# A change to a kernel

A Trainium2 kernel in raw Bass. Each change is traced through the code before it is run; then its result is given, and at the end why.

## The inputs

From the reference program:

~~~python
kernel_name = 'mk_gnn_resnorm_d4_gnn_r32_5e09a2'
~~~

The reference program's inputs, by name, type and shape:

~~~text
x: float32 [3125, 128]
src: int32 [50000]
dst: int32 [50000]
edge_attr_128: float32 [50000, 128]
L0_gnn_u: float32 [1, 64]
L0_gnn_W1a: float32 [256, 256]
L0_gnn_b1a: float32 [256]
L0_gnn_W1b: float32 [256, 256]
L0_gnn_b1b: float32 [256]
L0_gnn_W2a: float32 [384, 256]
L0_gnn_b2a: float32 [256]
L0_gnn_W2b: float32 [256, 128]
L0_gnn_b2b: float32 [128]
L1_gnn_W1: float32 [128, 128]
L1_gnn_att_src1: float32 [4, 32]
L1_gnn_att_dst1: float32 [4, 32]
L1_gnn_b1: float32 [128]
L1_gnn_W2: float32 [128, 128]
L1_gnn_att_src2: float32 [1, 128]
L1_gnn_att_dst2: float32 [1, 128]
L1_gnn_b2: float32 [128]
L2_gnn_Ws0: float32 [128, 256]
L2_gnn_Wn0: float32 [128, 256]
L2_gnn_b0: float32 [256]
L2_gnn_Ws1: float32 [256, 256]
L2_gnn_Wn1: float32 [256, 256]
L2_gnn_b1: float32 [256]
L2_gnn_Ws2: float32 [256, 128]
L2_gnn_Wn2: float32 [256, 128]
L2_gnn_b2: float32 [128]
L3_gnn_mlp_w: float32 [128, 128]
L3_gnn_mlp_b: float32 [128]
L3_gnn_scale: float32 [128]
~~~

## The kernel

This version passes the check below. Parts that the changes do not touch are left out, as marked.

~~~python
from contextlib import ExitStack
import concourse.bass as bass
from concourse import mybir
F32 = mybir.dt.float32
BF16 = mybir.dt.bfloat16
I32 = mybir.dt.int32
ALU = mybir.AluOpType
ACT = mybir.ActivationFunctionType
AX_X = mybir.AxisListType.X
P = 128
N_NODES, N_EDGES, D = 3125, 50000, 128
NB = -(-N_EDGES // P)
NT = 26
NODES = NT * P
S = NB + NT - 1
G = 4
UNROLL = 4
NG = S // G
CH = 98
NCH = 4
BCH = S // 4
# ... lines 22 to 28 stand in the diff
NEG = -1.0e30
EPS = 1e-5
HEADS = 4
assert NG % UNROLL == 0 and UNROLL % 2 == 0 and S % (2 * G) == 0 and NCH * CH >= NB and NCOL * COLS == NODES and S <= 512 and NT * P > N_NODES + 1
assert all(n > LAG + 1 and NB + RING_FIRST[k] <= 16 * n * G for k, n in RING_GROUPS.items())
WEIGHTS = {"W1a": (2, 256), "W1bT": (2, 256), "W2a": (3, 256), "W2b": (2, 128), "gW1": (1, 128), "gW2": (1, 128),
# ... lines 35 to 39 left out
    at, out = 0, {}
# ... lines 41 to 46 left out
PASSES = ["mlp", "gat1", "gat2", "sage0", "sage1", "sage2", "pool"]
ROW = {"mlp": 256, "gat1": D + HEADS, "gat2": D + 1, "sage0": 128, "sage1": 256, "sage2": 128, "pool": 128}
SUMS = {"mlp": 2 * P + 1, "gat1": D + 2 * HEADS, "gat2": D + 2, "sage0": P, "sage1": 2 * P, "sage2": P, "pool": 2 * D}
GAT = {"gat1": (0, HEADS), "gat2": (1, 1)}
BATCH = 8
NK = NG // BATCH
STEPS = BATCH * G
GAT_RING = 3 * STEPS
GAT_RING_AT = NT * (D + 2 * HEADS)
WEIGH, ADD, MARK = BATCH + 4, BATCH + 6, 6
# ... lines 57 to 65 left out
NPACK = -(-NT // 4)
# ... lines 67 to 81 left out
RING_COUNT = ring_counts()
def program(nc, edges_i, src_blocks, ea_blocks, x_rows, xT_in, wpack, rpack, out):
    with ExitStack() as ctx:
# ... lines 85 to 92 left out
        ps = ctx.enter_context(nc.psum_tensor("ps", [P, 8, 512], F32))
        big = sb("big", [P, 6, NODES])
        x_sb = sb("x_sb", [P, NT, D])
        xT = sb("xT", [P, NODES])
# ... lines 97 to 100 left out
        ident = sb("ident", [P, P])
        ones = sb("ones", [P, P])
# ... lines 103 to 109 left out
        tile_i = sb("tile_i", [1, S], I32)
        block_i = sb("block_i", [1, S], I32)
        slot_i = {"mlp": sb("slot_mlp", [1, S], I32), "sage": sb("slot_sage", [1, S], I32)}
# ... lines 113 to 126 left out
        onehot = sb("onehot", [P, 2, G, P])
        ea_sb = sb("ea_sb", [P, 2, G, P])
        s_run = sb("s_run", [P, 2, G * P])
        w_run = sb("w_run", [P, 2, G * P])
        flat = big[:, :, :].rearrange("p a n -> p (a n)")
        def part_of_big(at, n):
            return flat[:, at:at + n]
        def groups_in(tile, first=0):
            words = tile.rearrange("p g f -> p (g f)") if len(tile.shape) == 3 else tile
            return [words[:, at:at + G * P].rearrange("p (g e) -> p g e", g=G) for at in range(first, words.shape[1], G * P)]
# ... lines 137 to 143 stand in the diff
            return onehots_of(k)[g % len(onehots_of(k))]
        lo = 3 * NODES
        MLP_RING = lo - RING_FIRST["mlp"] * ROW["mlp"]
        halves = [run[:, :, :].rearrange("p b n -> p (b n)").rearrange("p (g f) -> p g f", g=G) for run in (s_run, w_run)]
        elus = h_sb[:, :, :].rearrange("p t f -> p (t f)")[:, 0:2 * G * 257].rearrange("p (b g f) -> p b g f", b=2, g=G)
# ... lines 149 to 158 left out
        rel_T = part_of_big(GAT_RING_AT + GAT_RING * ROW["gat1"], 512).bitcast(BF16).rearrange("p (b n) -> p b n", b=2)
        assert GAT_RING_AT + GAT_RING * ROW["gat1"] + 512 <= 6 * NODES
        y_words = y_sb[:, :, :].rearrange("p t f -> p (t f)")
        weighted = y_words[:, 0:1088].rearrange("p (b g f) -> p b g f", b=2, g=G)
        logits = y_words[:, 1088:1216]
# ... lines 164 to 166 left out
        weights_T = y_words[:, 1856:2112].rearrange("p (k e) -> p k e", k=2)
        masks = y_words[:, 2112:2368].bitcast(BF16).rearrange("p (b k e) -> p b k e", b=2, k=2)
        carries = y_words[0:HEADS, 2368:2368 + 2 * (STEPS + 2)]
        carries_spread = y_words[0:HEADS, 2496:2752]
        row_ends = y_words[:, 2752:2768]
        row_inits = y_words[:, 2768:2770]
        any_ends = y_words[0:HEADS, 2772:2772 + 2 * STEPS]
        step_of_row, head_of_row = chain[:, 0:STEPS], chain[:, 32:32 + HEADS]
# ... lines 175 to 210 left out
        def weight(name, c, m0=0, m=None):
            n = WEIGHTS[name][1]
            at = W_AT[name] + c * n + m0
            return w_sb[:, at:at + (n - m0 if m is None else m)]
# ... lines 215 to 255 left out
        ring_filled = [sem(f"ring_filled{q}") for q in range(max(RING_GROUPS.values()))]
# ... lines 257 to 261 left out
        onehot_ready, summed, accumulated = sem("onehot_ready"), sem("summed"), sem("accumulated")
        ea_loaded = [sem("ea_loaded0"), sem("ea_loaded1")]
# ... lines 264 to 267 left out
        squares_ready, term_done, rel_ready, taken = (
            sem("squares_ready"), sem("term_done"), sem("rel_ready"), sem("taken"))
        batch_gathered = [sem(f"batch_gathered{q}") for q in range(3)]
        masks_loaded = [sem("masks_loaded0"), sem("masks_loaded1")]
        terms_joined, logits_ready, logits_turned = sem("terms_joined"), sem("logits_ready"), sem("logits_turned")
        ends_ready, ends_turned = sem("ends_ready"), sem("ends_turned")
        carries_ready, carry_scaled, carries_turned = sem("carries_ready"), sem("carry_scaled"), sem("carries_turned")
        below_max_ready, weights_ready, weights_turned, weighed = (
            sem("below_max_ready"), sem("weights_ready"), sem("weights_turned"), sem("weighed"))
# ... lines 277 to 279 left out
        def has(g, back=0):
            return not isinstance(g, int) or 0 <= g - back < NG
        def early(x, n):
            return isinstance(x, int) and x < n
        def slots(eng, slot, tail, head=2, tiles_of=None, ways=2):
            head = -(-head // UNROLL) * UNROLL
            def tiles(g, groups):
                if not tiles_of or not has(g, tiles_of[1]):
                    return [()] * groups
                values = step_values(tiles_of[0], tile_i, g - tiles_of[1], NT - 1, groups)
                return [(values[u * G:(u + 1) * G],) for u in range(groups)]
            for g in range(head):
                slot(g, g % ways, *tiles(g, 1)[0])
            with eng.Fori(head // UNROLL, NG // UNROLL) as i:
                values = tiles(i * UNROLL, UNROLL)
                for u in range(UNROLL):
                    slot(i * UNROLL + u, u % ways, *values[u])
            for g in range(NG, NG + tail):
                slot(g, g % ways, *tiles(g, 1)[0])
        def half(g, b):
            return g // 2 if isinstance(g, int) else (g - b) // 2
        def step_values(eng_type, ints, g, top, groups=1):
            return nc.values_load_multi_w_load_instructions(
                ints[0:1, bass.ds(g * G, groups * G)], engines=(eng_type,), min_val=0, max_val=top,
                skip_runtime_bounds_check_because="the merge path, counted on the chip, stays in the grid")[1]
        def step_ints(eng_type, ints, g, top):
            return nc.values_load_multi_w_load_instructions(
                ints[0:1, g * G:(g + 1) * G], engines=(eng_type,), min_val=0, max_val=top,
                skip_runtime_bounds_check_because="the merge path, counted on the chip, stays in the grid")[1]
        def pre(b):
            return ps[:, 2 * b:2 * b + 2, :].rearrange("p a n -> p (a n)").rearrange("p (g f) -> p g f", g=G)
        def sums_bank(g, j, width):
            return ps[:, 4 + 2 * (g % 2) + j // 2, (j % 2) * 256:(j % 2) * 256 + width]
        base = {k: NG * n for n, k in enumerate(PASSES)}
# ... lines 314 to 318 left out
        def sums_before(k):
            return G * NG * sum(p in SUMMED_ON_DVE for p in PASSES[:PASSES.index(k)])
        block = ctx.enter_context(nc.Block())
        @block.sync
        def _(sp):
# ... lines 324 to 356 left out
            def attention_rows(k):
# ... lines 358 to 360 left out
                for g in range(NG):
# ... lines 362 to 369 left out
                    if g >= 2:
                        sp.wait_ge(rel_ready, n * NG + g - 1)
# ... lines 372 to 393 left out
            for u, tiles in enumerate(packs(4)):
                sp.wait_ge(x_ready, 3 * NPACK + u + 1)
# ... lines 396 to 401 left out
        def _(pool):
            pool.iota(iota_i[:, :], pattern=[[1, S]], base=0, channel_multiplier=0).then_inc(iotas_ready, 1)
            pool.iota(part_i[:, :], pattern=[[0, 1]], base=0, channel_multiplier=1).then_inc(iotas_ready, 1)
            pool.wait_ge(src_ready, 1)
            def gather_pass(k, *freed):
                to, loaded = [rows[:, 0], rows[:, 1]], gathered
                pool.wait_ge(table_written, 16 * TABLE_PARTS * (PASSES.index(k) + 1))
                for g in range(NG):
# ... lines 410 to 412 left out
                    for j in range(G):
                        step = g * G + j
                        pool.indirect_dma_start(
                            to[g % 2][:, j, 0:ROW[k]], None, table[k],
                            bass.IndirectOffsetOnAxis(src_idx[:, step:step + 1], 0)).then_inc(loaded[g % 2], 16)
            def gather_blocks(k, freed, at, lag):
                ring, n = ring_of(k), RING_GROUPS[k]
                pool.wait_ge(table_written, 16 * TABLE_PARTS * (PASSES.index(k) + 1))
                for j in range(NBG):
                    if j >= n:
                        pool.wait_ge(freed, at + j - n + lag)
                    for block in range(j * G, min((j + 1) * G, NB)):
                        if k == "mlp" and block == n * G - RING_FIRST[k]:
                            pool.wait_ge(slots_ready, 1)
                        pool.indirect_dma_start(
                            ring[:, (block + RING_FIRST[k]) % (n * G), :], None, table[k],
                            bass.IndirectOffsetOnAxis(src_block[:, block:block + 1], 0))\
                            .then_inc(ring_filled[j % n], 16)
            def gather_steps(k):
# ... lines 432 to 434 left out
                for g in range(NG):
                    if g >= GAT_RING // G:
                        pool.wait_ge(weighed, n * NG + g - GAT_RING // G + 1)
                    for step in range(g * G, (g + 1) * G):
                        pool.indirect_dma_start(
                            ring[:, step % GAT_RING, :], None, table[k],
                            bass.IndirectOffsetOnAxis(src_idx[:, step:step + 1], 0))\
                            .then_inc(batch_gathered[g // BATCH % 3], 16)
# ... lines 443 to 451 left out
        def _(pe):
# ... lines 453 to 466 left out
            def row_products(name, per, width, terms, bias, wait_for=None):
                for u, tiles in enumerate(packs(per)):
# ... lines 469 to 471 left out
                    for i, t in enumerate(tiles):
                        to = bank[:, i * width:(i + 1) * width]
# ... lines 474 to 524 left out
            for k in range(2):
                pe.matmul(bank[0:1, 0:256], weight("b1b", 0, k, 1), weight("W2a", 1 + k), start=(k == 0), stop=False)
            pe.wait_ge(read_by["dve"], fills_read(FIRST_FILL["Wc"] + 2, "dve"))
            for m in range(2):
                mm = pe.matmul(bank[0:1, 0:256], neg_one[:, :], Wc[:, m, :], start=False, stop=(m == 1))
            mm.then_inc(fill_done, 1)
            pe.wait_ge(att_built, 1)
            pe.matmul(fill("att", 0)[:, 0:2 * HEADS], weight("gW1T", 0), att_block[:, :], start=True, stop=True)\
# ... lines 533 to 560 stand in the diff
                for u, tiles in enumerate(packs(4)):
                    bank = fill("mT", 7 * m + u)
                    for i, t in enumerate(tiles):
                        mm = pe.transpose(bank[:, i * P:(i + 1) * P], mean[:, t, m * P:(m + 1) * P], ident[:, :])
# ... lines 565 to 575 left out
            def wait_for_hidden(tiles):
                pe.wait_ge(hid0_ready, 2 * -(-(tiles[-1] + 1) * P // COLS))
            row_products("out0", 4, D, [(big[:, 0, :], weight("W2b", 0)), (big[:, 1, :], weight("W2b", 1))], None,
                         wait_for_hidden)
            turn_rows("x1T", lambda t: x_sb[:, t, :], x_ready)
            pe.wait_ge(read_by["act"], fills_read(FIRST_FILL["h1"], "act"))
            row_products("h1", 3, D + 2 * HEADS, [(xT, gcat["gat1"][:, :])], None)
            def attention_pass(k):
# ... lines 584 to 604 stand in the diff
                    pe.wait_ge(ends_ready, batch_at + x + 1)
                    for i in range(4):
                        mm = pe.matmul(ps[0:heads, 1, P + i * STEPS:P + (i + 1) * STEPS],
                                       row_ends[0:R, i * heads:(i + 1) * heads], step_of_row[0:R, :],
                                       start=True, stop=True)
                    mm.then_inc(ends_turned, 1)
                def turn_carries(x):
                    pe.wait_ge(carries_ready, batch_at + x + 1)
                    for i in range(2):
# ... lines 614 to 620 stand in the diff
                    mm.then_inc(carries_turned, 1)
# ... lines 622 to 650 stand in the diff
                    pe.wait_ge(gathered[b], 16 * G * (loads_before(k) + half(x, b) + 1))
                    pe.wait_ge(ea_loaded[b], 16 * G * (NG // 2 + half(x, b) + 1))
                    if not early(x, 2):
                        pe.wait_ge(hp_ready, x - 1)
                    for j in range(G):
                        to = ps[:, b, j * P:(j + 1) * P]
                        pe.matmul(to, ident[:, :], ea_sb[:, b, j, :], start=True, stop=False)
# ... lines 658 to 670 left out
                def finish(x, b):
                    pe.wait_ge(turned_ready, x + 1)
                    pe.wait_ge(onehot_ready, all_at + x + 1)
                    for j in range(G):
                        if not early(x, 1) and j % 2 == 0:
                            pe.wait_ge(accumulated, sums_before(k) + G * (x - 1) + j + 2)
# ... lines 677 to 694 left out
            turn_rows("x2T", lambda t: x_sb[:, t, :], x_ready, NPACK)
            def clear_sums():
                for bank in range(7):
                    n = min(512, NODES - bank * 512)
# ... lines 699 to 738 stand in the diff
                    mm = pe.matmul(to, big[:, 1, pick(t)], weight("Ws2", 1), start=False, stop=True)
                mm.then_inc(self_done, 1)
            pe.wait_ge(slots_ready, 2)
            pe.wait_ge(read_by["act"], fills_read(FIRST_FILL["aT"], "act"))
            sum_pass("sage0")
            pe.wait_ge(sums_read, NPACK)
# ... lines 745 to 747 left out
            pe.wait_ge(hidden_ready, 2 * NCOL)
# ... lines 749 to 751 left out
            pe.wait_ge(agg_scaled, 2 * NPACK)
# ... lines 753 to 765 left out
            pe.wait_ge(read_by["act"], fills_read(FIRST_FILL["last"], "act"))
            sum_pass("sage2")
            pe.wait_ge(sums_read, 3 * NPACK)
            softmax_pass("pool")
            for u, tiles in enumerate(packs(4)):
# ... lines 771 to 776 left out
                pe.wait_ge(read_by["act"], fills_read(FIRST_FILL["last"] + 2 * u + 1, "act"))
# ... lines 778 to 781 left out
        def _(act):
            links = [0]
            def link(ins):
                links[0] += 1
                ins.then_inc(act_link, 1)
                act.wait_ge(act_link, links[0])
# ... lines 788 to 796 left out
            def copy_rows(name, per, width, to, func=ACT.Copy):
                for u, tiles in enumerate(packs(per)):
                    bank = filled(name, u)[:, 0:len(tiles) * width].rearrange("p (t f) -> p t f", f=width)
                    act.activation(to[:, tiles[0]:tiles[-1] + 1, 0:width], bank, func).then_inc(read_by["act"], 1)
# ... lines 801 to 807 left out
            def square_distances(k, x, b, values):
                if not early(x, 2):
                    act.wait_ge(summed, base[k] + x - 1)
# ... lines 811 to 814 left out
            def mark_edges(nth, x, b):
                act.wait_ge(squares_ready, SQUARED.index(nth) * NG + x + 1)
                act.activation(onehot[:, b], onehot[:, b], ACT.Relu, bias=ones[:, 0:1], scale=-1.0)\
                   .then_inc(onehot_ready, 1)
# ... lines 819 to 827 left out
            def exponentials_of_hidden(g):
# ... lines 829 to 831 left out
                act.activation(halves[g % 2], pre(g % 2), ACT.Relu, scale=-1.0).then_inc(parts_ready, 1)
# ... lines 833 to 863 left out
            def norm(n):
                for u in range(NPACK):
                    act.wait_ge(centered, (n - 1) * NPACK + u + 1)
# ... lines 867 to 873 left out
            def mark_nodes_of(k, g):
                n = len(onehots_of(k))
                if g >= n:
                    act.wait_ge(summed, base[k] + g - n + 1)
# ... lines 878 to 882 left out
                act.activation(onehot_of(k, g), onehot_of(k, g), ACT.Relu, bias=ones[:, 0:1], scale=-1.0)\
                   .then_inc(onehot_ready, 1)
            def attention_pass(k):
                n, heads = GAT[k]
                batch_at, R = n * NK, heads * STEPS
# ... lines 888 to 892 left out
                def make_weights(x):
# ... lines 894 to 896 left out
                    act.activation(weights_T[0:R, 0, :], below_max[0:R, :], ACT.Exp).then_inc(weights_ready, 1)
                stages = {BATCH + 2: scale_carry, BATCH + 3: make_weights}
# ... lines 899 to 976 left out
                act.activation(xT[:, at], filled("last", 2 * u)[:, 0:len(tiles) * P], ACT.Copy).then_inc(read_by["act"], 1)
            norm(4)
        @block.vector
        def _(dve):
            links = [0]
            def link(ins):
                links[0] += 1
                ins.then_inc(dve_link, 1)
                dve.wait_ge(dve_link, links[0])
# ... lines 986 to 1056 left out
            for i in range(2):
                dve.tensor_scalar(att_block[:, i * HEADS:(i + 1) * HEADS], head_mask[:, :],
                                  weight("att1", 0, i, 1), None, ALU.mult).then_inc(terms_built, 1)
            dve.wait_ge(terms_built, 2)
            dve.sem_inc(att_built, 1)
# ... lines 1062 to 1072 left out
            def adding(k, g, tiles, bank_of, acc):
                def add(j):
                    to = acc(tiles[j])
                    done = sums_before(k) + G * g + j
                    if not (isinstance(done, int) and done == 0):
                        dve.wait_ge(accumulated, done)
                    dve.tensor_tensor(to, to, bank_of(j), ALU.add).then_inc(accumulated, 1)
# ... lines 1080 to 1088 left out
            def add_node_terms(g):
                slots_of = step_ints(mybir.EngineType.DVE, slot_i["mlp"], g, RING_GROUPS["mlp"] * G - 1)
                blocks = min(g, NBG - 1)
                dve.wait_ge(edge_product, g + 1)
                dve.wait_ge(ring_filled[blocks % RING_GROUPS["mlp"]], RING_COUNT["mlp", blocks])
# ... lines 1094 to 1108 left out
                accumulate("mlp", g, tiles, lambda j: ps[:, 4 + j, 0:SUMS["mlp"]].unsqueeze(1),
                           lambda t: mean[:, bass.ds(t, 1), :])
# ... lines 1111 to 1118 left out
            dve.wait_ge(accumulated, G * NG)
            link(dve.tensor_scalar(inv_row[:, :].unsqueeze(2), mean[:, :, 2 * P:2 * P + 1], 1.0, None, ALU.max))
            link(dve.reciprocal(inv_row[:, :], inv_row[:, :]))
            link(dve.tensor_tensor(mean, mean, inv_row[:, :].unsqueeze(2).to_broadcast([P, NT, SUMS["mlp"]]),
                                   ALU.mult))
            dve.sem_inc(mean_ready, 1)
# ... lines 1125 to 1151 left out
            def norm(n, *makers):
# ... lines 1153 to 1166 left out
                dve.wait_ge(squares_summed, first + NPACK)
# ... lines 1168 to 1173 left out
                dve.wait_ge(x_ready, first + NPACK)
# ... lines 1175 to 1178 left out
            def wait_for_join(u):
                dve.wait_ge(read_by["dve"], fills_read(FIRST_FILL["out0"] + u + 1, "dve"))
                dve.sem_inc(y_made, 1)
            norm(1, join_mlp, wait_for_join)
            def split_terms(k):
# ... lines 1184 to 1192 left out
                dve.sem_inc(adst_ready, 1)
            def attention_pass(k):
                n, heads = GAT[k]
                at, batch_at, width, R = n * NG, n * NK, SUMS[k], heads * STEPS
                acc, ring = sum_rows(k), ring_of_gat(k)
                last_U, first_V, rest_V = STEPS, STEPS + 1, STEPS + 2
                link(dve.memset(carries[0:heads, :], NEG))
                zero(k, acc)
                def head_rows(of):
                    return of.rearrange("p (h s) -> p s h", h=heads)
                def mark_nodes(g):
                    dve.wait_ge(rel_loaded[g % 2], 16 * (at // 2 + g // 2 + 1))
                    if g >= 2:
                        dve.wait_ge(term_done, at + g - 1)
                    ins = dve.tensor_scalar(rel_T[:, g % 2, :], rel_b[:, g % 2, :], part[:, 0:1], None, ALU.is_equal)
                    ins.then_inc(rel_ready, 1)
                    if g % BATCH == 0:
                        x = g // BATCH
                        dve.wait_ge(rel_ready, at + g + 1)
                        link(dve.tensor_copy(first_node[:, x % 2:x % 2 + 1], rel_T[:, g % 2, 0:1]))
                def make_logits(x):
                    dve.wait_ge(term_done, at + (x + 1) * BATCH)
                    parts = ps[:, 0, 0:STEPS * 3 * heads].rearrange("p (s k h) -> p s h k", s=STEPS, k=3)
                    dve.tensor_reduce(head_rows(logits[:, 0:R]), parts, AX_X, ALU.add).then_inc(terms_joined, 1)
# ... lines 1217 to 1225 left out
                def find_ends(x):
# ... lines 1227 to 1230 left out
                    dve.wait_ge(logits_turned, batch_at + x + 1)
# ... lines 1232 to 1239 left out
                def run_carries(x):
# ... lines 1241 to 1243 left out
                    last, first = (ps[0:heads, 1, P + i * STEPS:P + (i + 1) * STEPS] for i in (2, 3))
# ... lines 1245 to 1247 left out
                    dve.tensor_tensor_scan(carries[0:heads, 1:last_U + 1], any_start, last, old, ALU.add, ALU.max)
                    link(dve.tensor_tensor_scan(carries[0:heads, first_V:first_V + STEPS][:, ::-1], any_end[:, ::-1],
                                                first[:, ::-1], NEG, ALU.add, ALU.max))
                    drop = carry_drop[0:heads, :]
                    if x:
                        link(dve.tensor_tensor(drop, old, carries[0:heads, first_V:first_V + 1], ALU.subtract))
                        dve.tensor_scalar(drop, drop, 0.0, None, ALU.min)
                    inits = carries[0:heads, :].rearrange("p (k s) -> p k s", k=2)[:, :, 0:STEPS]
                    dve.tensor_tensor(carries_spread[0:heads, 0:2 * R].rearrange("p (k h s) -> p k h s", k=2, h=heads),
                                      inits.unsqueeze(2).to_broadcast([heads, 2, heads, STEPS]),
                                      ident[0:heads, 0:heads].unsqueeze(1).unsqueeze(3)
                                      .to_broadcast([heads, 2, heads, STEPS]), ALU.mult).then_inc(carries_ready, 1)
                def find_maxima(x):
                    b = x % 2
                    dve.wait_ge(carries_turned, batch_at + x + 1)
                    if x:
                        dve.scalar_tensor_tensor(tile_scale[:, 0:heads], ps[:, 1, 2 * P + 4:2 * P + 4 + heads], -1.0,
                                                 first_node[:, b:b + 1].to_broadcast([P, heads]), ALU.add, ALU.mult)
                    link(dve.tensor_copy(row_inits[0:R, :], ps[0:R, 1, 2 * P:2 * P + 2]))
# ... lines 1267 to 1270 left out
                    link(dve.tensor_tensor_scan(segment_max[0:R, 1, :][:, ::-1], masks[0:R, b, 1, :][:, ::-1],
                                                segment_max[0:R, 0, :][:, ::-1], row_inits[0:R, 1:2], ALU.add, ALU.max))
                    dve.tensor_tensor(below_max[0:R, :], values(), segment_max[0:R, 1, :], ALU.subtract)
                    dve.scalar_tensor_tensor(weights_T[0:R, 1, :], masks[0:R, b, 1, :], 0.0, segment_max[0:R, 1, :],
                                             ALU.is_lt, ALU.mult).then_inc(below_max_ready, 1)
                def weigh(g):
                    x, s = divmod(g, BATCH)
                    if s == 0:
# ... lines 1279 to 1285 stand in the diff
                    dve.tensor_copy(weighted[:, g % 2, :, D:D + 2 * heads].rearrange("p g (k h) -> p g k h", k=2),
                                    both.rearrange("p (k h s) -> p s k h", k=2, h=heads)[:, steps, :, :])\
                       .then_inc(weighed, 1)
                def add_sums(g):
                    tiles = step_ints(mybir.EngineType.DVE, tile_i, g, NT - 1)
                    if g % BATCH == 0 and g:
                        dve.wait_ge(accumulated, sums_before(k) + G * g)
                        old = acc[:, bass.ds(tiles[0], 1), 0:D + heads].rearrange("p o (f h) -> p (o f) h", h=heads)
                        link(dve.tensor_tensor(old, old, tile_scale[:, 0:heads].unsqueeze(1)
                                               .to_broadcast([P, D // heads + 1, heads]), ALU.mult))
                    dve.wait_ge(summed, base[k] + g + 1)
                    accumulate(k, g, tiles, lambda j: sums_bank(g, j, width).unsqueeze(1),
                               lambda t: acc[:, bass.ds(t, 1), :])
                stages = {BATCH: make_logits, BATCH + 1: find_ends, BATCH + 2: run_carries, BATCH + 3: find_maxima}
# ... lines 1300 to 1310 left out
                dve.wait_ge(accumulated, sums_before(k) + G * NG)
                return acc
            def softmax_pass(k):
                all_at, width = base[k], SUMS[k]
# ... lines 1315 to 1335 left out
                def run_max(x, b):
                    dve.wait_ge(neg_loaded[b], 16 * (half(x, b) + 1))
# ... lines 1338 to 1353 left out
                def slot(s, b, tiles=None):
# ... lines 1355 to 1361 left out
                    if has(s, 5):
                        dve.wait_ge(summed, all_at + s - 4)
# ... lines 1364 to 1377 left out
                dve.wait_ge(accumulated, sums_before(k) + G * NG)
                return acc
            def attention_output(k, acc, bias):
# ... lines 1381 to 1418 left out
                def add_bias(u):
                    dve.wait_ge(loops_added, first + u + 1)
                    row = spread(bias).unsqueeze(1).to_broadcast([P, len(packs(4)[u]), D])
# ... lines 1422 to 1438 left out
            def join_attention(u):
                dve.wait_ge(attended, NPACK + u + 1)
# ... lines 1441 to 1444 left out
            def sum_pass(k):
                if k == "sage1":
                    for g in range(NG):
                        add_wide(g)
                    dve.wait_ge(accumulated, sums_before(k) + G * NG)
                dve.wait_ge(summed, base[k] + NG)
            def add_wide(g):
                tiles = step_values(mybir.EngineType.DVE, tile_i, g, NT - 1)
                dve.wait_ge(summed, base["sage1"] + g + 1)
                accumulate("sage1", g, tiles, lambda j: ps[:, 7, j * P:(j + 1) * P].unsqueeze(1),
                           lambda t: y_sb[:, bass.ds(t, 1), :])
            def scaled_sums(u, to):
# ... lines 1457 to 1462 stand in the diff
                dve.tensor_scalar(big[:, 4 + m, c * COLS:(c + 1) * COLS], ps[:, 7, 0:COLS],
                                  weight("sb0", 0)[:, m:m + 1], None, ALU.add).then_inc(self_read, 1)
            sum_pass("sage0")
            for u in range(NPACK):
# ... lines 1467 to 1473 stand in the diff
                dve.tensor_tensor(at, filled("sh0", u)[:, 0:COLS], at, ALU.add).then_inc(read_by["dve"], 1)
            dve.wait_ge(read_by["act"], fills_read(FIRST_FILL["sh0"], "act"))
            zero("sage1", y_sb[:, :, :])
            sum_pass("sage1")
            for u in range(NPACK):
# ... lines 1479 to 1481 left out
            dve.wait_ge(agg_scaled, 2 * NPACK)
            dve.sem_inc(sums_read, NPACK)
            dve.sem_inc(acc_zeroed, 1)
            dve.wait_ge(read_by["act"], fills_read(FIRST_FILL["last"], "act"))
            for u, tiles in enumerate(packs(4)):
                dve.wait_ge(self_done, 2 * NCOL + u + 1)
# ... lines 1488 to 1494 stand in the diff
                    ins = dve.scalar_tensor_tensor(y_sb[:, t, :], node_sums[:, t, :], inv_row[:, t:t + 1], y_sb[:, t, :],
                                                   ALU.mult, ALU.add)
                ins.then_inc(sums_read, 1)
            def add_residual(u):
                dve.wait_ge(sums_read, 2 * NPACK + u + 1)
# ... lines 1500 to 1514 left out
            def add_mlp_bias(u):
                bank = filled("last", 2 * u + 1)[:, 0:len(packs(4)[u]) * D].rearrange("p (t f) -> p t f", f=D)
                row = spread("mlp_b").unsqueeze(1).to_broadcast([P, len(packs(4)[u]), D])
                dve.tensor_tensor(y_sb[:, of_pack(u), :], bank, row, ALU.add).then_inc(read_by["dve"], 1)
            def scale_output(u):
                dve.wait_ge(read_by["dve"], fills_read(FIRST_FILL["last"] + 2 * u + 2, "dve"))
                row = spread("scale").unsqueeze(1).to_broadcast([P, len(packs(4)[u]), D])
# ... lines 1522 to 1586 left out
~~~

## The check

Each version is built for the chip and then run in the instruction-level simulator with its race detector on. The run must end, and the outputs must be finite and agree with the reference within bounds. A version can fail by a data race, a semaphore race, a deadlock, NaN or inf, wrong values, a read of memory that it has not written, or a refusal by the build. The simulator fills memory that was never written with NaN and refuses most reads of bytes that still belong to an earlier tile. The race detector takes semaphore waits and drains, with what follows from them, as order. Queue order serves between TensorE's matmuls and transposes, except in the row-tile case below; on another engine it does not order a compute instruction's write after an earlier compute instruction's read, whatever the distance. It also counts as data races, when nothing orders them, two engines on one PSUM bank and 32-partition quadrant, reads included; two matmuls from different row tiles of one tiling mode into one bank and quadrant; and two Pool instructions in which different Q7 cores both read or both write the same 16 partitions, the cores being counted from each operand's start partition. A wait on an engine's compute instruction covers its earlier compute instructions. Most reads of SBUF or PSUM bytes last written under another tensor's name are refused, padding included.

## Change 1, to the kernel above

~~~diff
--- before.py
+++ after.py
@@ -22,7 +22,8 @@
 COLS = 416
 NCOL = NODES // COLS
 PAD_NODE = NODES - 1
-RING_GROUPS = {"mlp": 12, "sage0": 13, "sage1": 13, "sage2": 13}
+RING_GROUPS = {"mlp": 12, "sage0": 12, "sage1": 12, "sage2": 12}
+SAGE_LOOP = 12
 RING_FIRST = {"mlp": 9, "sage0": 0, "sage1": 0, "sage2": 0}
 NBG = -(-NB // G)
 LAG = -(-(G - 1 + NT) // G)
@@ -137,7 +138,8 @@
         sage_onehots = [buf for tile in (onehot, rows, ea_sb) for b in range(2) for buf in groups_in(tile[:, b])]
         sage_onehots += [buf for tile in (w_run, s_run) for b in range(2) for buf in groups_in(tile[:, b, :])]
         gat_onehots = [buf for tile in (onehot, rows) for b in range(2) for buf in groups_in(tile[:, b])]
-        gat_onehots += [buf for tile in (w_run, s_run) for b in range(2) for buf in groups_in(tile[:, b, :])]
+        gat_onehots += [buf for b in range(2) for buf in groups_in(w_run[:, b, :])]
+        assert BATCH % len(gat_onehots) == 0 and SAGE_LOOP % len(sage_onehots) == 0
         def onehots_of(k):
             return sage_onehots if k in SAGE else gat_onehots
         def onehot_of(k, g):
@@ -533,28 +535,29 @@
               .then_inc(fill_done, 1)
             pe.matmul(fill("att", 1)[:, 0:2], weight("gW2T", 0), weight("att2", 0), start=True, stop=True)\
               .then_inc(fill_done, 1)
-            def edge_products(g):
-                if g >= 2:
+            def edge_products(g, b):
+                if not early(g, 2):
                     pe.wait_ge(elu_ready, g - 1)
-                pe.wait_ge(ea_loaded[g % 2], 16 * G * (g // 2 + 1))
+                pe.wait_ge(ea_loaded[b], 16 * G * (half(g, b) + 1))
                 for j in range(G):
-                    mm = pe.matmul(pre(g % 2)[:, j, :], ea_sb[:, g % 2, j, :], weight("W1a", 1), start=True, stop=True)
+                    mm = pe.matmul(pre(b)[:, j, :], ea_sb[:, b, j, :], weight("W1a", 1), start=True, stop=True)
                 mm.then_inc(edge_product, 1)
-            def sum_hidden(g):
+            def sum_hidden(g, b):
                 pe.wait_ge(elu_ready, g + 1)
                 pe.wait_ge(onehot_ready, g + 1)
                 for j in range(G):
-                    if g:
-                        pe.wait_ge(accumulated, G * (g - 1) + j + 1)
-                    mm = pe.matmul(ps[:, 4 + j, 0:SUMS["mlp"]], onehot[:, g % 2, j, :], elus[:, g % 2, j, :],
+                    if not early(g, 1) and j % 2 == 0:
+                        pe.wait_ge(accumulated, G * (g - 1) + j + 2)
+                    mm = pe.matmul(ps[:, 4 + j, 0:SUMS["mlp"]], onehot[:, b, j, :], elus[:, b, j, :],
                                    start=True, stop=True)
                 mm.then_inc(summed, 1)
+            def mlp_slot(g, b):
+                if has(g):
+                    edge_products(g, b)
+                if has(g, 2):
+                    sum_hidden(g - 2, b)
             pe.wait_ge(read_by["dve"], fills_read(FIRST_FILL["mT"], "dve"))
-            for g in range(NG + 2):
-                if g < NG:
-                    edge_products(g)
-                if g >= 2:
-                    sum_hidden(g - 2)
+            slots(pe, mlp_slot, 2)
             pe.wait_ge(mean_ready, 1)
             mean = sum_rows("mlp")
             for m in range(2):
@@ -584,21 +587,20 @@
                 n, heads = GAT[k]
                 at, batch_at, width, R = n * NG, n * NK, SUMS[k], heads * STEPS
                 pe.wait_ge(adst_ready, n + 1)
-                def add_terms(g):
-                    x, s = divmod(g, BATCH)
-                    tiles = step_ints(mybir.EngineType.PE, tile_i, g, NT - 1)
-                    pe.wait_ge(rel_ready, at + g + 1)
-                    if s == 0 and x:
+                def add_terms(x, s):
+                    tiles = step_values(mybir.EngineType.PE, tile_i, x * BATCH + s, NT - 1)
+                    pe.wait_ge(rel_ready, at + x * BATCH + s + 1)
+                    if s == 0 and not early(x, 1):
                         pe.wait_ge(terms_joined, batch_at + x)
                     for j in range(G):
                         at_j = (s * G + j) * 3 * heads
-                        mm = pe.matmul(ps[:, 0, at_j:at_j + 3 * heads], rel_T[:, g % 2, j * P:(j + 1) * P],
+                        mm = pe.matmul(ps[:, 0, at_j:at_j + 3 * heads], rel_T[:, s % 2, j * P:(j + 1) * P],
                                        adst[:, bass.ds(tiles[j], 1), 0:3 * heads].rearrange("p o h -> p (o h)"),
                                        start=True, stop=True)
                     mm.then_inc(term_done, 1)
                 def turn_logits(x):
                     pe.wait_ge(logits_ready, batch_at + x + 1)
-                    if x:
+                    if not early(x, 1):
                         pe.wait_ge(below_max_ready, batch_at + x)
                     pe.transpose(ps[0:R, 1, 0:P], logits[:, 0:R], ident[:, :]).then_inc(logits_turned, 1)
                 def turn_ends(x):
@@ -614,7 +616,7 @@
                         mm = pe.matmul(ps[0:R, 1, 2 * P + i:2 * P + i + 1],
                                        carries_spread[0:heads, i * R:(i + 1) * R], ones[0:heads, 0:1],
                                        start=True, stop=True)
-                    if x:
+                    if not early(x, 1):
                         pe.wait_ge(carry_scaled, n * (NK - 1) + x)
                         mm = pe.matmul(ps[:, 1, 2 * P + 4:2 * P + 4 + heads], ones[0:heads, :],
                                        carry_scale[0:heads, 0:heads], start=True, stop=True)
@@ -622,29 +624,36 @@
                 def turn_weights(x):
                     pe.wait_ge(below_max_ready, batch_at + x + 1)
                     pe.wait_ge(weights_ready, batch_at + x + 1)
-                    if x >= 2:
-                        pe.wait_ge(weighed, at + (x - 1) * BATCH)
+                    if not early(x, 1):
+                        pe.wait_ge(weighed, at + x * BATCH)
                     for i in range(2):
-                        mm = pe.transpose(ps[:, 2 + x % 2, i * R:(i + 1) * R], weights_T[0:R, i, :], ident[0:R, 0:R])
+                        mm = pe.transpose(ps[:, 2, i * R:(i + 1) * R], weights_T[0:R, i, :], ident[0:R, 0:R])
                     mm.then_inc(weights_turned, 1)
-                def sum_weighted(g):
+                def sum_weighted(x, s):
+                    g = x * BATCH + s
                     pe.wait_ge(weighed, at + g + 1)
                     pe.wait_ge(onehot_ready, base[k] + g + 1)
-                    if g >= 2:
+                    if not early(g, 2):
                         pe.wait_ge(accumulated, sums_before(k) + G * (g - 1))
                     for j in range(G):
-                        mm = pe.matmul(sums_bank(g, j, width), onehot_of(k, g)[:, j, :],
-                                       weighted[:, g % 2, j, 0:width], start=True, stop=True)
+                        mm = pe.matmul(sums_bank(s, j, width), onehot_of(k, s)[:, j, :],
+                                       weighted[:, s % 2, j, 0:width], start=True, stop=True)
                     mm.then_inc(summed, 1)
-                stages = {BATCH: turn_logits, BATCH + 1: turn_ends, BATCH + 2: turn_carries, BATCH + 3: turn_weights}
-                for q in range(NG + WEIGH):
-                    if q < NG:
-                        add_terms(q)
-                    for later, stage in stages.items():
-                        if q >= later and (q - later) % BATCH == 0 and (q - later) // BATCH < NK:
-                            stage((q - later) // BATCH)
-                    if q >= WEIGH:
-                        sum_weighted(q - WEIGH)
+                def slots_of_batch(x):
+                    for s in range(BATCH):
+                        if not isinstance(x, int) or x < NK:
+                            add_terms(x, s)
+                        if s < 4 and not early(x, 1):
+                            (turn_logits, turn_ends, turn_carries, turn_weights)[s](x - 1)
+                        late = WEIGH // BATCH + (s < WEIGH % BATCH)
+                        if not early(x, late) and (not isinstance(x, int) or x - late < NK):
+                            sum_weighted(x - late, (s - WEIGH) % BATCH)
+                for x in range(2):
+                    slots_of_batch(x)
+                with pe.Fori(2, NK) as x:
+                    slots_of_batch(x)
+                for x in range(NK, NK + 2):
+                    slots_of_batch(x)
             def softmax_pass(k):
                 all_at, width = base[k], SUMS[k]
                 def take(x, b):
@@ -699,40 +708,48 @@
                     pe.matmul(ps[:, bank, 0:n], ones[0:1, :], zeros[0:1, 0:n], start=True, stop=False,
                               skip_group_check=True)
             def sum_pass(k):
-                all_at = base[k]
                 ring = ring_of(k)
                 clear_sums()
-                for g in range(NG):
-                    b = g % 2
-                    tiles = step_ints(mybir.EngineType.PE, tile_i, g, NT - 1)
-                    slots_of = step_ints(mybir.EngineType.PE, slot_i["sage"], g, RING_GROUPS[k] * G - 1)
-                    blocks = min(g, NBG - 1)
-                    pe.wait_ge(ring_filled[blocks % RING_GROUPS[k]], RING_COUNT[k, blocks])
-                    pe.wait_ge(onehot_ready, all_at + g + 1)
+                def sum_group(i, u):
+                    g = i * SAGE_LOOP + u
+                    tiles = step_values(mybir.EngineType.PE, tile_i, g, NT - 1)
+                    slots_of = step_values(mybir.EngineType.PE, slot_i["sage"], g, RING_GROUPS[k] * G - 1)
+                    last = isinstance(g, int) and g >= NBG
+                    q = (NBG - 1) % RING_GROUPS[k] if last else u
+                    pe.wait_ge(ring_filled[q], RING_COUNT[k, NBG - 1] if last else RING_COUNT[k, u] + 16 * G * i)
+                    pe.wait_ge(onehot_ready, base[k] + g + 1)
                     def row(j, half):
                         return ring[:, bass.ds(slots_of[j], 1), half * P:(half + 1) * P].rearrange("p o f -> p (o f)")
                     for j in range(G):
                         to = node_sums[:, bass.ds(tiles[j], 1), :].rearrange("p o f -> p (o f)")
-                        mm = pe.matmul(to, onehot_of(k, g)[:, j, :], row(j, 0), start=False, stop=False, skip_group_check=True)
+                        mm = pe.matmul(to, onehot_of(k, u)[:, j, :], row(j, 0), start=False, stop=False, skip_group_check=True)
                     if k == "sage1":
-                        if g:
-                            pe.wait_ge(accumulated, sums_before(k) + G * g)
+                        pe.wait_ge(accumulated, sums_before(k) + G * g)
                         for j in range(G):
-                            mm = pe.matmul(ps[:, 7, j * P:(j + 1) * P], onehot_of(k, g)[:, j, :], row(j, 1),
+                            mm = pe.matmul(ps[:, 7, j * P:(j + 1) * P], onehot_of(k, u)[:, j, :], row(j, 1),
                                            start=True, stop=True)
                     mm.then_inc(summed, 1)
-                    if k == "sage0" and g % 6 == 5 and g // 6 < 2 * NCOL:
-                        column_self_term(g // 6)
-                    if k == "sage2" and g % 12 == 11 and g // 12 < NPACK:
-                        row_self_term(g // 12)
-            def column_self_term(u):
-                if u:
-                    pe.wait_ge(self_read, u)
-                c, m = divmod(u, 2)
-                pe.matmul(ps[:, 7, 0:COLS], weight("Ws0", 0, m * P, P), xT[:, c * COLS:(c + 1) * COLS],
+                loops = NBG // SAGE_LOOP
+                assert all(RING_COUNT[k, a * SAGE_LOOP + u] == RING_COUNT[k, u] + 16 * G * a
+                           for a in range(loops) for u in range(SAGE_LOOP)) and 2 * loops == 2 * NCOL and RING_GROUPS[k] == SAGE_LOOP
+                apart = 1 if k == "sage2" else 0
+                for u in range(apart * SAGE_LOOP):
+                    sum_group(0, u)
+                    if u < NPACK:
+                        row_self_term(u)
+                with pe.Fori(apart, loops) as i:
+                    for u in range(SAGE_LOOP):
+                        sum_group(i, u)
+                        if k == "sage0" and u % 6 == 5:
+                            column_self_term(i, u // 6)
+                for g in range(loops * SAGE_LOOP, NG):
+                    sum_group(loops, g - loops * SAGE_LOOP)
+            def column_self_term(c, m):
+                pe.wait_ge(self_read, 2 * c + m + 1)
+                pe.matmul(ps[:, 7, 0:COLS], weight("Ws0", 0, m * P, P), xT[:, bass.ds(c * COLS, COLS)],
                           start=True, stop=True).then_inc(self_done, 1)
             def row_self_term(u):
-                pe.wait_ge(self_read, 2 * NCOL + u)
+                pe.wait_ge(self_read, 2 * NCOL + 1 + u)
                 for i, t in enumerate(packs(4)[u]):
                     to = ps[:, 7, i * D:(i + 1) * D]
                     pe.matmul(to, big[:, 0, pick(t)], weight("Ws2", 0), start=True, stop=False)
@@ -1279,7 +1296,7 @@
                         dve.wait_ge(weights_turned, batch_at + x + 1)
                     steps = slice(s * G, (s + 1) * G)
                     slot_at = g * G % GAT_RING
-                    both = ps[:, 2 + x % 2, 0:2 * R]
+                    both = ps[:, 2, 0:2 * R]
                     p = head_rows(both[:, 0:R])[:, steps, :].unsqueeze(2).to_broadcast([P, G, D // heads, heads])
                     dve.tensor_tensor(weighted[:, g % 2, :, 0:D].rearrange("p g (f h) -> p g f h", h=heads),
                                       ring[:, slot_at:slot_at + G, 0:D].rearrange("p g (f h) -> p g f h", h=heads), p, ALU.mult)
@@ -1457,6 +1474,7 @@
                 return dve.tensor_tensor(to[:, of_pack(u), 0:D], node_sums[:, of_pack(u), :],
                                          per_node(inv_row[:, of_pack(u)]), ALU.mult)
             dve.sem_inc(acc_zeroed, 1)
+            dve.sem_inc(self_read, 1)
             for u in range(2 * NCOL):
                 c, m = divmod(u, 2)
                 dve.wait_ge(self_done, u + 1)
@@ -1467,7 +1485,7 @@
                 scaled_sums(u, y_sb).then_inc(agg_scaled, 1)
             dve.wait_ge(agg_scaled, NPACK)
             dve.sem_inc(sums_read, NPACK)
-            dve.wait_ge(self_read, 2 * NCOL)
+            dve.wait_ge(self_read, 2 * NCOL + 1)
             for u in range(2 * NCOL):
                 c, m = divmod(u, 2)
                 at = big[:, 4 + m, c * COLS:(c + 1) * COLS]
@@ -1488,7 +1506,7 @@
                 row = spread("sb2").unsqueeze(1).to_broadcast([P, len(tiles), D])
                 bank = ps[:, 7, 0:len(tiles) * D].rearrange("p (t f) -> p t f", f=D)
                 dve.tensor_tensor(y_sb[:, of_pack(u), :], bank, row, ALU.add).then_inc(self_read, 1)
-            dve.wait_ge(self_read, 2 * NCOL + NPACK)
+            dve.wait_ge(self_read, 2 * NCOL + 1 + NPACK)
             sum_pass("sage2")
             def join_sage(u):
                 for t in packs(4)[u]:
~~~

### Trace

**Step 1. Hunks in order.**
- Constants: the sage rings go from 13 groups to 12, and `SAGE_LOOP = 12` is new. This touches `ring_filled`, `RING_COUNT` and slot indices.
- `gat_onehots` loses the `s_run` buffers, and an assert is added.
- The mlp products on PE move into `slots` with Fori. This touches banks 0-3 and 4-7, and `elu_ready`, `ea_loaded`, `onehot_ready`, `accumulated`, `edge_product`, `summed`.
- Attention on PE: the flat `for q` with its `stages` dict becomes `slots_of_batch(x)`, with Fori over 2..NK. `turn_weights` uses bank 2 only.
- `sum_pass` on PE: loop of 12 groups, new wait arithmetic on `ring_filled`, self terms re-indexed.
- DVE: `both` reads bank 2; one extra `self_read` increment, and two waits raised by 1.

**Step 2. Constants.** NB = ceil(50000/128) = 391. S = 391 + 25 = 416, NG = 104, NBG = ceil(391/4) = 98, NK = 13, STEPS = 32, NCOL = 3328/416 = 8, NPACK = 7, LAG = ceil(29/4) = 8. The module assert holds for 12 groups: 12 > 9, and 391 <= 768. The declaration of `rows` is left out. At 256 words per row each half gives two 512-word groups, so gat has 2+4+2 = 8 buffers and sage has 2+4+2+2+2 = 12. Then 8 % 8 = 0 and 12 % 12 = 0, and the new asserts hold under that width.

**Step 3. mlp slots.** `slots(pe, mlp_slot, 2)` runs g = 0..3 as integers, then Fori(1, 26) with four slots each, then g = 104 and 105. At g = 0 and 1, `has(g, 2)` is false. At g = 2, `sum_hidden(0, 0)` runs and skips the `accumulated` wait. At g = 104, `edge_products` is skipped and `sum_hidden(102, 0)` runs. At g = 105 it is group 103 with b = 1. Does the thinned wait still protect banks 4+j? At j = 0 it asks `G * (g - 1) + 2`, which covers the adds of j = 0 and 1 of the previous group. At j = 2 it asks +4, covering j = 2 and 3. Each bank is read before it is rewritten. `half(g, b)` gives (g-b)//2, the same as g//2 for b = g%2. This hunk closes.

**Step 4. The single weights bank.** `turn_weights(x)` writes `ps[:, 2, ...]` while DVE's `weigh` reads `ps[:, 2, 0:2 * R]`. For x >= 1 it waits on `weighed` at `at + x * BATCH`, meaning all groups through batch x-1. That increment sits on `weigh`'s last instruction, a `tensor_copy` from the bank, and a wait on it covers the earlier DVE read. So no collision on bank 2. Can the stricter wait stall? Group 8x-1 is weighed from weights turned for batch x-1, an earlier PE stage, so it does not need `turn_weights(x)`. That order closes on `pe.wait_ge(weighed, at + x * BATCH)`.

**Step 5. Slot mapping of `slots_of_batch`.** WEIGH = 12, so `late = 1 + (s < 4)`. At x = 1, s = 4 (old q = 12) it calls `sum_weighted(0, 0)`. At x = 2, s = 0 (old q = 16) it calls `sum_weighted(0, 4)`. Both match group q - 12. The stages at x = 1, s = 0..3 are called with batch 0, matching old q = 8..11. A middle trip, x = 6 in the Fori: add_terms 48..55, stages of batch 5, sums of groups 36..43. The parities `s % 2` and `onehot_of(k, s)` equal those of g, since BATCH is 8 and there are 8 buffers.

**Step 6. The last trips.** `for x in range(NK, NK + 2)` gives x = 13 and 14. At x = 13 add_terms is skipped because 13 < 13 is false, stages run with batch 12, the last batch, and the sums cover groups 92..99. At x = 14, s = 0, is a stage called? The line is `if s < 4 and not early(x, 1):`. `early(14, 1)` is false, so `turn_logits(13)` is called. The removed code had the guard `(q - later) // BATCH < NK`, which at q = 112 gives 13 < 13, false. The new line has no such bound, though the `sum_weighted` line beside it keeps one.

**Step 7. What `turn_logits(13)` waits on.** In gat1, n = 0 and `batch_at` = 0, so `pe.wait_ge(logits_ready, batch_at + x + 1)` asks for 14. The increment of `logits_ready` is in left-out lines following `make_logits`. The per-batch threshold x + 1 fixes its count at one per batch, hence 13 in gat1. Could DVE go on to gat2 and supply the 14th? `make_logits(0)` of gat2 needs `term_done` at 104 + 8, which only PE's gat2 add_terms produce, behind this wait. Moreover DVE's gat1 `add_sums(100)` needs `summed` at base + 101, and PE's `sum_weighted(12, 4)`, group 100, is issued after `turn_logits(13)` in the same slot. PE waits for DVE and DVE waits for PE. This is a hang in gat1 on every schedule.

**Step 8. Sage ring waits.** Groups 0..95 are inside the loops, where the new assert covers RING_COUNT. The tail is g = 96..103 with i = 8, u = 0..7. At g = 97, `last` tests `g >= NBG`, 97 >= 98, false. The wait is therefore `RING_COUNT[k, 1] + 16 * G * 8`, which is 576 beyond the pass's start if group 1 gives 64. `gather_blocks` issues for j = 97 only blocks 388..390, as `min((j + 1) * G, NB)` is 391. So `ring_filled[1]` gets 8 × 64 + 48 = 560. The wait asks 16 too many: a second hang, in sage0, where the next pass's loads lie behind this pass. The assert stops at group 95 and does not see it.

**Step 9. Remaining places.** `self_read` gains 1 before the column loop, and `column_self_term(c, m)` waits for 2c + m + 1, so u = 0 needs that extra increment and u = 15 needs 16, which DVE's fifteen reads plus one supply. The row terms wait at 17 + u, and DVE's later waits are raised to match. For sage1, the `accumulated` wait without `if g` asks `sums_before(k)` at g = 0, already met by the earlier passes. Register-indexed `bass.ds(c * COLS, COLS)` is the moving operand's free dimension, the form used elsewhere on PE.

**Step 10. Weighing.** mlp has no fault found. The first fault met is `turn_logits(13)` at x = 14 in gat1, certain on every schedule; the sage0 wait at g = 97 would stop it later in any case. The asserts and operands show no build refusal, though register pressure in the twelve-group loop cannot be judged from the printed lines. The forecast is a deadlock in the first attention pass.

Verdict before the run: it deadlocks (chance of passing: 3 in 100).

### Result

The version deadlocked.

~~~text
DeadlockException: Deadlock detected!
simulate(): machine quiescent with 17 timeline(s) still parked — deadlock:
  core 0 I-12219: parked on SemWait { wait: SyncWait { sync_type: semaphore, id: 205, ant_name: Some("logits_ready"), wait_mode: sem_ge_imm, wait_value: Some(14), wait_reg: None }, receive_overhead_ns: 12 }
  core 0 I-23399: parked on SemWait { wait: SyncWait { sync_type: semaphore, id: 136, ant_name: Some("node_gaps"), wait_mode: sem_ge_imm, wait_value: Some(1), wait_reg: None }, receive_overhead_ns: 8 }
  core 0 I-3886: parked on SemWait { wait: SyncWait { sync_type: semaphore, id: 127, ant_name: Some("table_written"), wait_mode: sem_ge_imm, wait_value: Some(192), wait_reg: None }, receive_overhead_ns: 8 }
[cut]
~~~

## Trying a fix

Steps 6 and 7 found it: the parked wait on `logits_ready` for 14 is PE's `turn_logits(13)` at x = 14, with 13 batches in gat1. Step 8's sage0 wait at g = 97, 16 above the count, lies behind it and is mended too.

~~~diff
--- before.py
+++ after.py
@@ -644,5 +644,5 @@
                         if not isinstance(x, int) or x < NK:
                             add_terms(x, s)
-                        if s < 4 and not early(x, 1):
+                        if s < 4 and not early(x, 1) and (not isinstance(x, int) or x - 1 < NK):
                             (turn_logits, turn_ends, turn_carries, turn_weights)[s](x - 1)
                         late = WEIGH // BATCH + (s < WEIGH % BATCH)
@@ -715,5 +715,5 @@
                     tiles = step_values(mybir.EngineType.PE, tile_i, g, NT - 1)
                     slots_of = step_values(mybir.EngineType.PE, slot_i["sage"], g, RING_GROUPS[k] * G - 1)
-                    last = isinstance(g, int) and g >= NBG
+                    last = isinstance(g, int) and g >= NBG - 1
                     q = (NBG - 1) % RING_GROUPS[k] if last else u
                     pe.wait_ge(ring_filled[q], RING_COUNT[k, NBG - 1] if last else RING_COUNT[k, u] + 16 * G * i)
~~~

The stages now stop at batch 12, so x = 14 issues only the sums of groups 100 to 103. Group 97 waits for its own `RING_COUNT[k, 97]`, on the same `ring_filled[1]`, and groups 98 to 103 keep that wait. Neither edit drops a needed wait or adds storage. What remains is a fault in the sage or pool passes that the first deadlock hid, such as the twelve-buffer ring on left-out lines; that risk looks modest. Chance of passing: 85 in 100.

The patched version passed the check.

The run confirms that the two edits together clear the check; it was not run on a chip. The patch cures the fault: no call in gat1 asks for a fourteenth `logits_ready`, and no order or overlap is given up. It does not prove the second hunk, which no run tested alone. That hunk rests on the recount of step 8 and on full counts in the left-out `ring_counts`.

## Why change 1 failed

The deciding rule comes from the code: a wait must have an increment that can meet it. Before the change, the stage guard bounded the batches in attention, and `blocks = min(g, NBG - 1)` gave the partial group 97 its own count in the sage passes. A chip would hang too; the Trainium skill, on debugging hangs, lists unsatisfiable semaphore waits as a cause. Not run on a chip.

The trace in hindsight. Steps 6 and 7 decided it and hold. Step 7 rested on the left-out increment of `logits_ready`; the parked wait agrees with it. Step 8's second hang was not reached in the failing run, and the patched version mends it in the same try, so no run showed it alone; its arithmetic recounts as given if the left-out `ring_counts` holds full counts. Step 2's buffer counts rested on the left-out declaration of `rows`; the asserts did not stop the build. Step 10's doubt about registers is settled for this build, which reached simulation.

To carry over. When a flat pipelined loop becomes head, Fori and tail, recheck every stage's upper bound in the tail trips. Compare the wait value of each extra call with the increments still to come, and count a partial last group by hand.
